# A change to a kernel

A Trainium2 kernel in raw Bass. Each change is traced through the code before it is run; then its result is given, and at the end why.

## The inputs

From the reference program:

~~~python
kernel_name = 'mk_audio_tower_d1_tok_audfeat512_r4_936d05'
~~~

The reference program's inputs, by name, type and shape:

~~~text
x: float32 [64, 32, 250]
L0_tok_W_ve: float32 [128, 32]
L0_tok_b_ve: float32 [128]
L0_tok_W_lin: float32 [128, 128]
L0_tok_b_lin: float32 [128]
L0_attn_w_qkv: float32 [384, 128]
L0_attn_w_out: float32 [128, 128]
L0_attn_b_out: float32 [128]
L0_ffn_attn_w: float32 [128, 1]
L0_ffn_attn_b: float32 [1]
L0_ffn_gate_w: float32 [128, 8]
L0_ffn_gate_b: float32 [8]
L0_ffn_w1: float32 [8, 128, 512]
L0_ffn_b1: float32 [8, 512]
L0_ffn_w2: float32 [8, 512, 128]
L0_ffn_b2: float32 [8, 128]
~~~

## The kernel

This version passes the check below. Parts that the changes do not touch are left out, as marked.

~~~python
import math
from contextlib import ExitStack
import numpy as np
import concourse.bass as bass
from concourse import mybir
F32 = mybir.dt.float32
BF16 = mybir.dt.bfloat16
U32 = mybir.dt.uint32
ALU = mybir.AluOpType
ACT = mybir.ActivationFunctionType
AX_X = mybir.AxisListType.X
B, C, T = 64, 32, 250
D = 128
NH, HD = 8, 16
E, HID, TOPK = 8, 512, 2
P = 125
NT = T // P
U = 4
G = B // U
HC = HID // D
VW = HD + 1
RING = 4
ALPHA = 0.1
LAMBDA = -math.log(0.9)
Q_SCALE = 1.0 / (math.sqrt(HD) * LAMBDA)
EPS = 1e-5
ROWS_DOT, ROWS_MAX = 3 * HD, 96
ROW_K, ROW_1, ROW_M = ROWS_MAX, ROWS_MAX + 1, ROWS_MAX + 2
ROWS_ALL = ROWS_MAX + 4
HG = 4
CG = D // HG
# ... lines 32 to 47 left out
    def __init__(self, first, u):
        self.first, self.u = first, u
    def plus(self, k):
        carry, u = divmod(self.u + k, U)
        return Row(self.first + U * carry if carry else self.first, u)
    @property
    def static(self):
        return isinstance(self.first, int)
    def count(self, each=1, upto=None):
        upto = each if upto is None else upto
        return self.first * each + (self.u * each + upto)
    @property
    def index(self):
        return self.first + self.u if self.u or self.static else self.first
    @property
    def exists(self):
        return not self.static or 0 <= self.first + self.u < B
    def after(self, k):
        return not self.static or self.first + self.u - k >= 0
def run_pipeline(eng, iteration):
    for i in range(-4, U):
        iteration(Row(0, 0).plus(i))
    with eng.Fori(U, B - 2 * U, U) as first:
        for u in range(U):
            iteration(Row(first, u))
    for i in range(B - 2 * U, B + 2):
        iteration(Row(0, 0).plus(i))
def dma_count(row, each):
    return 16 * each * (row.first // U + 1) if row.static else row.first * (16 * each // U) + 16 * each
def precedes_group(row, u):
    return row.exists and row.u == u and (not row.static or row.first + U < B)
def attention_phase(nc, h_all, xt_all, sg_all, consts, x, W_ve, W_lin_T, b_ve, b_lin, w_qkv_T,
                    w_out_T, b_out, attn_w, gate_w):
    with ExitStack() as ctx:
        def sb(name, shape, dt=F32):
            return ctx.enter_context(nc.sbuf_tensor(name, shape, dt))
        def sem(name):
            return ctx.enter_context(nc.semaphore(name))
        def bank(name):
            return ctx.enter_context(nc.psum_tensor(name, [D, 512], F32))
# ... lines 88 to 112 left out
        h_raw = sb("h_raw", [D, NT, D])
        h_in = sb("h_in", [D, NT, D])
        st1, st2 = sb("st1", [D, NT, 6]), sb("st2", [D, NT, 6])
        mv1, mv2 = sb("mv1", [D, NT, 2]), sb("mv2", [D, NT, 2])
        ve1, ve2 = sb("ve1", [D, 2, NT]), sb("ve2", [D, 2, NT])
        rs1, rs2 = sb("rs1", [D, 2, NT]), sb("rs2", [D, 2, NT])
        xn1, xn2 = sb("xn1", [D, NT, D]), sb("xn2", [D, NT, D])
        x1t = sb("x1t", [D, T])
        parts = sb("parts", [D, 4, T], BF16)
        v_sb = sb("v_sb", [D, RING, NT, NH, VW])
# ... lines 123 to 139 left out
        scratch = [nc.dram_tensor(f"scratch{i}", (4, D, T), BF16, kind="Internal").ap() for i in range(2)]
# ... lines 141 to 147 left out
        s_ends = sem("x_ends")
        (s_emb, s_hraw, s_hin, s_hres, s_st1, s_ag1, s_ve1, s_rp1, s_rs1, s_xn1, s_x1t, s_x1e, s_qk,
         s_qkh, s_qkl, s_v, s_vsb) = (sem(n) for n in (
            "embedded", "embedding_out", "bias_added", "residual_kept", "stats1", "aggr1", "var1",
# ... lines 152 to 156 left out
        (s_oev, s_oq, s_rec, s_on, s_ot, s_otb, s_prj, s_h2, s_st2, s_ag2, s_ve2, s_rp2, s_rs2, s_xn2,
         s_x2t, s_x2h, s_x2l, s_sg, s_sgo) = (sem(n) for n in (
            "o_out", "o_by_token", "recip", "o_normed", "o_turned", "o_turned_out", "o_projected",
            "h2_made", "stats2", "aggr2", "var2", "power2", "rstd2", "norm2", "norm2_turned",
            "norm2_hi", "norm2_lo", "router_product", "router_out"))
        def head(which, row, h, rows, lo, n):
            return stacks[0:rows, row.u, which, h, lo:lo + n]
        def x_group(group):
            return x.rearrange("(g q) c t -> g (q c) t", q=U)[group]
        def wide(a, n=NT):
            return a.rearrange("p (o d) -> p o d", o=1).broadcast_to([a.shape[0], n, a.shape[1]])
        block = ctx.enter_context(nc.Block())
        @block.sync
        def _(sp):
# ... lines 171 to 176 left out
            sp.dma_start(b_ve_col, b_ve.rearrange("(d o) -> d o", o=1)).then_inc(s_w, 16)
            sp.dma_start(b_lin_row, b_lin.partition_broadcast(D)).then_inc(s_w, 16)
            sp.dma_start(b_out_row[:], b_out.partition_broadcast(D)).then_inc(s_w, 16)
            sp.dma_start(w_q_raw, w_qkv_T[:, 0:D]).then_inc(s_w, 16)
            sp.dma_start(w_att[:, 1:3, :], w_qkv_T[:, D:3 * D].rearrange("p (a d) -> p a d", a=2)).then_inc(s_w, 16)
            sp.dma_start(w_att[:, 3, :], w_out_T).then_inc(s_w, 16)
            sp.dma_start(wrf[:, 0:1], attn_w).then_inc(s_w, 16)
            sp.dma_start(wrf[:, 1:1 + E], gate_w).then_inc(s_w, 16)
            sp.wait_ge(s_keep, 2 + 2 * RING)
            def max_rows(row):
                sp.wait_ge(s_mr, row.count())
                sp.dma_start(stacks[ROW_M:ROW_M + 2, row.u, 0, :, :].rearrange("r h (t p) -> r (h t) p", t=NT),
                             mxt[:]).then_inc(s_mrow[row.u], 16)
            def parts_out(row):
                sp.wait_ge(s_qkh, row.count())
                sp.wait_ge(s_qkl, row.count())
                sp.dma_start(scratch[row.u % 2].rearrange("g p t -> p g t"), parts[:]).then_inc(s_parts[row.u], 16)
            def stack(row):
                sp.wait_ge(s_parts[row.u], dma_count(row, 1))
                for which, to, first, n in ((0, 0, 0, 2), (1, 0, 2, 1), (0, 2, 1, 1), (1, 1, 2, 2)):
                    sp.dma_start(stacks[to * HD:(to + n) * HD, row.u, which, :, :],
                                 scratch[row.u % 2][first:first + n].rearrange("g (d h) t -> g d (h t)", d=HD)
                                 ).then_inc(s_stack[row.u], 16)
            def iteration(i):
                emb, new, nxt = i.plus(4), i.plus(3), i.plus(1)
                if new.exists:
                    parts_out(new)
                if nxt.exists:
                    max_rows(nxt)
                if new.exists:
                    stack(new)
                if precedes_group(emb, 0):
                    sp.wait_ge(s_diff, emb.first // U + 1)
                    sp.dma_start(x_raw[:], x_group(emb.first // U + 1)).then_inc(s_x, 16)
            run_pipeline(sp, iteration)
        @block.gpsimd
        def _(pool):
            pool.memset(power[:], -0.5).then_inc(s_pv, 1)
            pool.memset(v_sb[:], 1.0).then_inc(s_pv, 1)
            pool.wait_ge(s_pv, 2)
            pool.wait_ge(s_w, 16 * 10)
            pool.wait_ge(s_pw, 2)
            def embed_out(row):
                pool.wait_ge(s_hraw, row.count())
                if row.after(1):
                    pool.wait_ge(s_xn1, row.plus(-1).count(NT))
                    pool.wait_ge(s_hres, row.plus(-1).count())
                pool.tensor_tensor(h_in[0:P, :, :], h_raw[0:P, :, :], wide(bias_in[0:P, :]), ALU.add).then_inc(s_hin, 1)
            def keep_residual(row):
                pool.wait_ge(s_hin, row.count())
                pool.tensor_tensor(h_all[0:P, row.index, :].rearrange("p (t d) -> p t d", t=NT), h_in[0:P, :, :],
                                   wide(b_out_row[0:P, :]), ALU.add).then_inc(s_hres, 1)
            def deviation(row, ve, rs, s_var, s_pow, s_rs):
                pool.wait_ge(s_var, row.count(2))
                pool.tensor_tensor(rs[0:P, 0, :], ve[0:P, 0, :], power[0:P, :], ALU.pow).then_inc(s_pow, 1)
                pool.wait_ge(s_pow, row.count())
                pool.tensor_tensor(rs[0:P, 1, :], ve[0:P, 1, :], rs[0:P, 0, :], ALU.mult).then_inc(s_rs, 1)
            def iteration(i):
                emb, done = i.plus(4), i.plus(-2)
                if emb.exists:
                    embed_out(emb)
                if done.exists:
                    deviation(done, ve2, rs2, s_ve2, s_rp2, s_rs2)
                if emb.exists:
                    deviation(emb, ve1, rs1, s_ve1, s_rp1, s_rs1)
                    keep_residual(emb)
            run_pipeline(pool, iteration)
        @block.scalar
        def _(act):
            act.wait_ge(s_pv, 2)
            def embed_out(row):
                act.wait_ge(s_emb, row.count())
                if row.after(1):
                    act.wait_ge(s_hin, row.plus(-1).count())
                act.copy(h_raw[0:P, :, :].rearrange("p t d -> p (t d)"), ps_in[0:P, 0:NT * D]).then_inc(s_hraw, 1)
            def normed(row, src, rs, xn, s_rs, s_turned, s_done):
                act.wait_ge(s_rs, row.count())
                if row.after(1):
                    act.wait_ge(s_turned, row.plus(-1).count())
                for t in range(NT):
                    act.activation(xn[0:P, t, :], src(t), ACT.Identity, bias=rs[0:P, 1, t:t + 1],
                                   scale=rs[0:P, 0, t:t + 1]).then_inc(s_done, 1)
            def norm1_out(row):
                act.wait_ge(s_x1t, row.count())
                if row.after(1):
                    act.wait_ge(s_v, row.plus(-1).count())
                act.copy(x1t[:], ps_in[:, 0:T]).then_inc(s_x1e, 1)
            def qk_hi(row):
                act.wait_ge(s_qk, row.count())
                if row.after(1):
                    act.wait_ge(s_parts[(row.u - 1) % RING], dma_count(row.plus(-1), 1))
                act.copy(parts[:, 1:3, :], ps_qk[:, 0:2 * T].rearrange("p (a t) -> p a t", a=2)).then_inc(s_qkh, 1)
            def v_out(row):
                act.wait_ge(s_v, row.count())
                act.copy(v_sb[0:P, row.u, :, :, 0:HD],
                         ps_tail[0:P, 0:NT * D].rearrange("p (t h d) -> p t h d", t=NT, h=NH)).then_inc(s_vsb, 1)
            def exps(row, h):
                act.wait_ge(s_st, row.count(NH, h + 1))
                if h % HG == 0 and row.after(1):
                    act.wait_ge(s_pvp, row.plus(-1).count(2, h // HG + 1))
                act.activation(pt[0:P, h, :, :].rearrange("p a t -> p (a t)"),
                               ps_st[h % 2][0:P, 0:NT * T], ACT.Exp, scale=LAMBDA).then_inc(s_exp, 1)
            def max_out(row):
                act.wait_ge(s_mt, row.count())
                if row.after(1):
                    act.wait_ge(s_mrow[(row.u - 1) % RING], dma_count(row.plus(-1), 1))
                act.copy(mxt[:], ps_max[0:2 * NH * NT, :]).then_inc(s_mr, 1)
            def o_out(row, g):
                act.wait_ge(s_pvp, row.count(2, g + 1))
                if row.after(1):
                    act.wait_ge(s_oq, row.plus(-1).count())
                act.copy(o_sb[:, g, :], ps_o[:, 0:T]).then_inc(s_oev, 1)
            def o_turned_out(row):
                act.wait_ge(s_ot, row.count())
                if row.after(1):
                    act.wait_ge(s_prj, row.plus(-1).count())
                act.copy(ot[:], ps_tail[:, 0:T]).then_inc(s_otb, 1)
            def norm2_hi(row):
                act.wait_ge(s_x2t, row.count())
                act.copy(xt_all[:, row.index, 0, :], ps_qk[:, 0:T]).then_inc(s_x2h, 1)
            def iteration(i):
                emb, new, nxt, old, done = i.plus(4), i.plus(3), i.plus(1), i.plus(-1), i.plus(-2)
                for h in range(NH):
                    if i.exists:
                        exps(i, h)
                    if h == 1 and new.exists:
                        qk_hi(new)
                    if h == 1 and emb.exists:
                        embed_out(emb)
                    if h == 2 and old.exists:
                        o_out(old, 1)
                    if h == 2 and new.exists:
                        v_out(new)
                    if h == 3 and nxt.exists:
                        max_out(nxt)
                    if h == 3 and done.exists:
                        normed(done, lambda t: h_all[0:P, done.index, t * D:(t + 1) * D], rs2, xn2, s_rs2, s_x2t, s_xn2)
                    if h == 4 and emb.exists:
                        normed(emb, lambda t: h_in[0:P, t, :], rs1, xn1, s_rs1, s_x1t, s_xn1)
                    if h == 5 and done.exists:
                        norm2_hi(done)
                    if h == 5 and old.exists:
                        o_turned_out(old)
                    if h == 6 and i.exists:
                        o_out(i, 0)
                    if h == 6 and emb.exists:
                        norm1_out(emb)
            run_pipeline(act, iteration)
        @block.vector
        def _(dve):
            dve.memset(keep[:], 1.0 - ALPHA).then_inc(s_prep, 1)
            dve.memset(x_diff[:, 0:1], 0.0).then_inc(s_prep, 1)
            dve.memset(w_emb[:], 0.0).then_inc(s_prep, 1)
            dve.memset(ps_o[:, 0:T], 0.0).then_inc(s_prep, 1)
            dve.wait_ge(s_const, 32)
            dve.tensor_copy(identb[:], identf[:]).then_inc(s_keep, 1)
            dve.tensor_copy(diag[:].rearrange("p a t -> p (a t)"), const[:, D:D + NT * P]).then_inc(s_keep, 1)
            for which in range(2):
                at = D + NT * P + which * T
                for r in range(RING):
                    dve.tensor_copy(stacks[:, r, which, :, :], wide(const[:, at:at + T], NH)).then_inc(s_keep, 1)
            dve.wait_ge(s_w, 16 * 10)
            dve.tensor_scalar(w_att[:, 0, :], w_q_raw, Q_SCALE, None, ALU.mult).then_inc(s_wv, 1)
            dve.tensor_copy(wrh[:], wrf[:]).then_inc(s_wv, 1)
            dve.wait_ge(s_wv, 2)
            dve.tensor_tensor(wrl[:], wrf[:], wrh[:], ALU.subtract).then_inc(s_wv, 1)
            dve.tensor_scalar(b_ve_wide, identf[:], 0.0, b_ve_col, ALU.mult, ALU.add).then_inc(s_wv, 1)
            dve.wait_ge(s_pw, 1)
            dve.wait_ge(s_prep, 4)
            dve.tensor_tensor(bias_in[:], ps_in[:, D:2 * D], b_lin_row, ALU.add).then_inc(s_pw, 1)
            for q in range(U):
                r = slice(q * C, (q + 1) * C)
                dve.tensor_scalar(w_emb[r, q, :], ps_in[r, 0:D], ALPHA / 2, None, ALU.mult).then_inc(s_pw, 1)
            kept = keep[:].broadcast_to([D, T - 1])
            def differences(group):
                dve.wait_ge(s_x, group * 16 + 16)
                dve.tensor_tensor(x_diff[:, 1:T], x_raw[:, 1:T], x_raw[:, 0:T - 1], ALU.subtract).then_inc(s_diff, 1)
                dve.wait_ge(s_diff, group + 1)
                dve.tensor_scalar(starts[:], x_diff[:, 0:T:T - 1], 1.0 / ALPHA, None, ALU.mult).then_inc(s_ends, 1)
            def average_forward(group):
                dve.wait_ge(s_ends, group * 3 + 1)
                dve.tensor_tensor_scan(x_left[:, 1:T], kept, x_diff[:, 1:T], starts[:, 0:1],
                                       ALU.mult, ALU.add).then_inc(s_scan, 1)
                dve.tensor_copy(x_left[:, 0:1], starts[:, 0:1]).then_inc(s_ends, 1)
            def average_backward(group):
                dve.wait_ge(s_scan, group * 2 + 1)
                dve.tensor_tensor_scan(x_diff[:, T - 2::-1], kept, x_diff[:, T - 2::-1], starts[:, 1:2],
                                       ALU.mult, ALU.add).then_inc(s_scan, 1)
                dve.tensor_copy(x_diff[:, T - 1:T], starts[:, 1:2]).then_inc(s_ends, 1)
            def both_averages(group, last_row):
                dve.wait_ge(s_scan, group * 2 + 2)
                dve.wait_ge(s_ends, group * 3 + 3)
                if last_row is not None:
                    dve.wait_ge(s_emb, last_row.count())
                dve.tensor_tensor(x_sum[:], x_left[:], x_diff[:], ALU.add).then_inc(s_smooth, 1)
                dve.wait_ge(s_smooth, group * 2 + 1)
                dve.memset(x_diff[:, 0:1], 0.0).then_inc(s_smooth, 1)
            def score_max(row, h):
                dve.wait_ge(s_s, row.count(NH, h + 1))
                if h == 0 and row.after(1):
                    dve.wait_ge(s_ml, row.plus(-1).count())
                dve.tensor_reduce(mx[0:P, h * NT:(h + 1) * NT],
                                  ps_s[h % 2][0:P, 0:NT * T].rearrange("p (a t) -> p a t", a=NT),
                                  AX_X, ALU.max).then_inc(s_max, 1)
            def max_parts(row):
                dve.wait_ge(s_max, row.count(NH))
                if row.after(1):
                    dve.wait_ge(s_mt, row.plus(-1).count())
                dve.tensor_copy(mxp[0:P, 0, :], mx[0:P, :]).then_inc(s_mh, 1)
                dve.wait_ge(s_mh, row.count())
                dve.tensor_tensor(mxp[0:P, 1, :], mx[0:P, :], mxp[0:P, 0, :], ALU.subtract).then_inc(s_ml, 1)
            def stats(row, src, st, s_stat):
                for t in range(NT):
                    dve.bn_stats(st[0:P, t, :], src(t)).then_inc(s_stat, 1)
            def aggregate(row, st, mv, ve, s_agg, s_var):
                for t in range(NT):
                    dve.bn_aggr(mv[0:P, t, :], st[0:P, t, :]).then_inc(s_agg, 1)
                dve.wait_ge(s_agg, row.count(NT))
                dve.tensor_scalar(ve[0:P, 0, :], mv[0:P, :, 1], EPS, None, ALU.add).then_inc(s_var, 1)
                dve.tensor_scalar(ve[0:P, 1, :], mv[0:P, :, 0], -1.0, None, ALU.mult).then_inc(s_var, 1)
            def low(row, dst, psum, hi, s_hi, s_lo):
                dve.wait_ge(s_hi, row.count())
                dve.tensor_tensor(dst, psum, hi, ALU.subtract).then_inc(s_lo, 1)
            def o_normed(row):
                dve.wait_ge(s_oq, row.count())
                o = ps_tail[0:P, :].rearrange("p (t h d) -> p t h d", t=NT, h=NH)
                dve.reciprocal(o_rec[0:P, :, :], o[:, :, :, HD]).then_inc(s_rec, 1)
                dve.wait_ge(s_rec, row.count())
                rec = o_rec[0:P, :, :].rearrange("p t (h o) -> p t h o", o=1).broadcast_to([P, NT, NH, HD])
                dve.tensor_tensor(o_n[0:P, :, :, :], o[:, :, :, 0:HD], rec, ALU.mult).then_inc(s_on, 1)
            def residual(row):
                dve.wait_ge(s_prj, row.count())
                dve.wait_ge(s_hres, row.count())
                h = h_all[0:P, row.index, :]
                dve.tensor_tensor(h, ps_tail[0:P, 0:NT * D], h, ALU.add).then_inc(s_h2, 1)
            def router_out(row):
                dve.wait_ge(s_sg, row.count())
                dve.tensor_copy(sg_all[0:P, row.index, :, :].rearrange("p t e -> p (t e)"),
                                ps_o[0:P, 0:NT * (1 + E)]).then_inc(s_sgo, 1)
            differences(0)
            average_forward(0)
            average_backward(0)
            both_averages(0, None)
            def iteration(i):
                emb, new, mid, nxt, old, done = (i.plus(k) for k in (4, 3, 2, 1, -1, -2))
                for h in range(NH):
                    if h == 0 and done.exists:
                        dve.wait_ge(s_h2, done.count())
                    if h == 1 and done.exists:
                        dve.wait_ge(s_st2, done.count(NT))
                    if h == 3 and emb.exists:
                        dve.wait_ge(s_st1, emb.count(NT))
                    row, g = (nxt, NH - 1) if h == 0 else (mid, h - 1)
                    if row.exists:
                        score_max(row, g)
                    if h == 0 and nxt.exists:
                        max_parts(nxt)
                    if h == 0 and done.exists:
                        stats(done, lambda t: h_all[0:P, done.index, t * D:(t + 1) * D], st2, s_st2)
                    if h == 1 and done.exists:
                        aggregate(done, st2, mv2, ve2, s_ag2, s_ve2)
                    if h == 1 and new.exists:
                        low(new, parts[:, 0:4:3, :], ps_qk[:, 0:2 * T].rearrange("p (a t) -> p a t", a=2),
                            parts[:, 1:3, :], s_qkh, s_qkl)
                    if h == 2 and emb.exists:
                        dve.wait_ge(s_hin, emb.count())
                        stats(emb, lambda t: h_in[0:P, t, :], st1, s_st1)
                    if h == 3 and emb.exists:
                        aggregate(emb, st1, mv1, ve1, s_ag1, s_ve1)
                    if h == 4 and old.exists:
                        o_normed(old)
                    if h == 5 and done.exists:
                        low(done, xt_all[:, done.index, 1, :], ps_qk[:, 0:T], xt_all[:, done.index, 0, :],
                            s_x2h, s_x2l)
                    if h == 7 and old.exists:
                        residual(old)
                    if h == 7 and done.exists:
                        router_out(done)
                    if precedes_group(emb, U - 1):
                        group = emb.first // U + 1
                        if h == 2:
                            differences(group)
                        if h == 3:
                            average_forward(group)
                        if h == 5:
                            average_backward(group)
                        if h == 6:
                            both_averages(group, emb)
            run_pipeline(dve, iteration)
        @block.tensor
        def _(pe):
            pe.wait_ge(s_w, 16 * 10)
            pe.matmul(ps_in[:, 0:D], w_ve_wide, w_linT, start=True, stop=True)
            pe.wait_ge(s_wv, 4)
            pe.matmul(ps_in[:, D:2 * D], b_ve_wide, w_linT, start=True, stop=True).then_inc(s_pw, 1)
            pe.wait_ge(s_pw, 2 + U)
            pe.wait_ge(s_keep, 2 + 2 * RING)
            def embed(row):
                if row.u == 0:
                    pe.wait_ge(s_smooth, row.first // U * 2 + 1)
                if row.after(1):
                    pe.wait_ge(s_x1e, row.plus(-1).count())
                for t in range(NT):
                    last = pe.matmul(ps_in[0:P, t * D:(t + 1) * D], x_sum[:, t * P:(t + 1) * P],
                                     w_emb[:, row.u, :], start=True, stop=True)
                last.then_inc(s_emb, 1)
            def turn(dst, src):
                for t in range(NT):
                    last = pe.transpose(dst[:, t * P:(t + 1) * P], src(t), identf[0:P, 0:P])
                return last
            def turn_norm1(row):
                if row.after(3):
                    pe.wait_ge(s_mr, row.plus(-3).count())
                pe.wait_ge(s_xn1, row.count(NT))
                turn(ps_in, lambda t: xn1[0:P, t, :]).then_inc(s_x1t, 1)
            def qk(row):
                pe.wait_ge(s_x1e, row.count())
                if row.after(6):
                    pe.wait_ge(s_x2l, row.plus(-6).count())
                elif row.after(1):
                    pe.wait_ge(s_qkl, row.plus(-1).count())
                for a in range(2):
                    last = pe.matmul(ps_qk[:, a * T:(a + 1) * T], w_att[:, a, :], x1t[:], start=True, stop=True)
                last.then_inc(s_qk, 1)
            def values(row):
                if row.after(5):
                    pe.wait_ge(s_h2, row.plus(-5).count())
                elif row.after(1):
                    pe.wait_ge(s_vsb, row.plus(-1).count())
                for t in range(NT):
                    last = pe.matmul(ps_tail[0:P, t * D:(t + 1) * D], x1t[:, t * P:(t + 1) * P], w_att[:, 2, :],
                                     start=True, stop=True)
                last.then_inc(s_v, 1)
            def scores(row, h):
                if h == 0:
                    pe.wait_ge(s_stack[row.u], dma_count(row, 4))
                if h >= 2 or row.after(1):
                    pe.wait_ge(s_max, row.count(NH, h - 1))
                for t in range(NT):
                    last = pe.matmul(ps_s[h % 2][0:P, t * T:(t + 1) * T], head(0, row, h, ROWS_MAX, t * P, P),
                                     head(1, row, h, ROWS_MAX, 0, T), start=True, stop=True)
                last.then_inc(s_s, 1)
            def turn_max(row):
                pe.wait_ge(s_ml, row.count())
                if row.plus(3).exists:
                    pe.wait_ge(s_hraw, row.plus(3).count())
                else:
                    pe.wait_ge(s_mr, row.plus(-1).count())
                pe.transpose(ps_max[0:2 * NH * NT, :], mxp[0:P, :, :].rearrange("p a h -> p (a h)"),
                             identb[0:P, 0:P]).then_inc(s_mt, 1)
            def scores_t(row, h):
                if h == 0:
                    pe.wait_ge(s_mrow[row.u], dma_count(row, 1))
                if h >= 2 or row.after(1):
                    pe.wait_ge(s_exp, row.count(NH, h - 1))
                for t in range(NT):
                    dst = ps_st[h % 2][0:P, t * T:(t + 1) * T]
                    pe.matmul(dst, head(1, row, h, ROWS_ALL, t * P, P), head(0, row, h, ROWS_ALL, 0, T),
                              start=True, stop=True)
                    last = pe.matmul(dst[:, t * P:(t + 1) * P], identb[0:P, 0:P], diag[0:P, t, :],
                                     start=False, stop=True, skip_group_check=True)
                last.then_inc(s_st, 1)
            def weigh(row, g):
                pe.wait_ge(s_exp, row.count(NH, HG * (g + 1)))
                if g == 0:
                    pe.wait_ge(s_vsb, row.count())
                    if row.after(1):
                        pe.wait_ge(s_oev, row.plus(-1).count(2))
                elif row.after(2):
                    pe.wait_ge(s_sgo, row.plus(-2).count())
                else:
                    pe.wait_ge(s_oev, row.count(2, 1))
                for k in range(NT):
                    for j in range(HG):
                        last = pe.matmul(ps_o[CG * j:CG * j + VW, 0:T],
                                         v_sb[0:P, row.u, k, HG * g + j, :], pt[0:P, HG * g + j, k, :],
                                         start=(k == 0), stop=(k == NT - 1))
                last.then_inc(s_pvp, 1)
            def turn_to_tokens(row):
                if row.plus(4).exists:
                    pe.wait_ge(s_vsb, row.plus(4).count())
                else:
                    pe.wait_ge(s_h2, row.plus(-1).count())
                pe.wait_ge(s_oev, row.count(2))
                for t in range(NT):
                    for g in range(2):
                        last = pe.transpose(ps_tail[0:P, (2 * t + g) * D:(2 * t + g + 1) * D],
                                            o_sb[:, g, t * P:(t + 1) * P], identf[:])
                last.then_inc(s_oq, 1)
            def turn_o(row):
                pe.wait_ge(s_on, row.count())
                turn(ps_tail, lambda t: o_n[0:P, t, :, :].rearrange("p h d -> p (h d)")).then_inc(s_ot, 1)
            def project(row):
                pe.wait_ge(s_otb, row.count())
                for t in range(NT):
                    last = pe.matmul(ps_tail[0:P, t * D:(t + 1) * D], ot[:, t * P:(t + 1) * P], w_att[:, 3, :],
                                     start=True, stop=True)
                last.then_inc(s_prj, 1)
            def turn_norm2(row):
                if row.plus(5).exists:
                    pe.wait_ge(s_qkl, row.plus(5).count())
                pe.wait_ge(s_xn2, row.count(NT))
                turn(ps_qk, lambda t: xn2[0:P, t, :]).then_inc(s_x2t, 1)
            def router(row):
                if row.plus(2).exists:
                    pe.wait_ge(s_oev, row.plus(2).count(2, 1))
                else:
                    pe.wait_ge(s_sgo, row.plus(-1).count())
                pe.wait_ge(s_x2l, row.count())
                for t in range(NT):
                    dst = ps_o[0:P, t * (1 + E):(t + 1) * (1 + E)]
                    for n, (part, w) in enumerate(((0, wrh), (0, wrl), (1, wrh))):
                        last = pe.matmul(dst, xt_all[:, row.index, part, t * P:(t + 1) * P], w[:],
                                         start=(n == 0), stop=(n == 2))
                last.then_inc(s_sg, 1)
            def iteration(i):
                emb, new, mid, nxt, old, done = (i.plus(k) for k in (4, 3, 2, 1, -1, -2))
                for h in range(NH):
                    if i.exists:
                        scores_t(i, h)
                    row, g = (nxt, NH - 1) if h == 0 else (mid, h - 1)
                    if row.exists:
                        scores(row, g)
                    if h == 0 and new.exists:
                        qk(new)
                    if h == 0 and emb.exists:
                        embed(emb)
                    if h == 1 and old.exists:
                        weigh(old, 1)
                    if h == 2 and new.exists:
                        values(new)
                    if h == 2 and nxt.exists:
                        turn_max(nxt)
                    if h == 3 and old.exists:
                        turn_to_tokens(old)
                    if h == 4 and i.exists:
                        weigh(i, 0)
                    if h == 4 and done.exists:
                        turn_norm2(done)
                    if h == 5 and old.exists:
                        turn_o(old)
                    if h == 6 and emb.exists:
                        turn_norm1(emb)
                    if h == 7 and old.exists:
                        project(old)
                    if h == 7 and done.exists:
                        router(done)
            run_pipeline(pe, iteration)
def experts_phase(nc, h_all, xt_all, sg_all, consts, attn_b, gate_b, w1, b1, w2, b2, out):
    with ExitStack() as ctx:
        def sb(name, shape, dt=F32):
            return ctx.enter_context(nc.sbuf_tensor(name, shape, dt))
        def sem(name):
            return ctx.enter_context(nc.semaphore(name))
        def bank(name):
            return ctx.enter_context(nc.psum_tensor(name, [D, 512], F32))
        ps_h = [bank(f"ps_h{i}") for i in range(4)]
        ps_e = [bank(f"ps_e{i}") for i in range(2)]
        ps_y = bank("ps_y")
        ps_r = bank("ps_r")
        const = sb("const2", [D, D])
        identf = const[:]
        w1s = sb("w1s", [D, E, 2, HID], BF16)
        w2s = sb("w2s", [D, E, 2, HC, D], BF16)
        w1f = sb("w1f", [D, 2, HID])
        w2f = sb("w2f", [D, 2, HC, D])
        b1f = sb("b1f", [E, HID])
        b2f = sb("b2f", [E, D])
        attn_b_col = sb("attn_b_col", [B, 1])
        gate_b_row = sb("gate_b_row", [B, E])
        ones = sb("ones", [D, D])
        iota = sb("iota", [B, E])
        tok = sb("tok", [B, T])
        tok_e = sb("tok_e", [B, T])
        tok_w = sb("tok_w", [B, T])
        small = sb("small", [B, 16])
        tok_wt = sb("tok_wt", [D, NT, B])
        pooled = sb("pooled", [D, NT, B, E])
        logit = sb("logit", [B, E])
        gate_e = sb("gate_e", [B, E])
        gate = sb("gate", [B, E])
        top = sb("top", [B, 8])
        top_i = sb("top_i", [B, 8], U32)
        top_f = sb("top_f", [B, TOPK])
        weight = sb("weight", [B, TOPK])
        spread = sb("spread", [B, TOPK, B])
        onehot = sb("onehot", [B, TOPK, E])
        onehot_t = sb("onehot_t", [E, TOPK * B])
        chosen = sb("chosen", [1, B * TOPK], U32)
        weight_bc = sb("weight_bc", [D, TOPK, B])
        b1_sel = sb("b1_sel", [D, HC, TOPK, B])
        b2_sel = sb("b2_sel", [D, TOPK, B])
        hid = sb("hid", [D, TOPK, HC, T])
        hid_h = sb("hid_h", [D, TOPK, HC, T], BF16)
        hid_l = sb("hid_l", [D, TOPK, HC, T], BF16)
        eo = sb("eo", [D, TOPK, T])
        y0 = sb("y0", [D, T])
        y = sb("y", [D, T])
        out_sb = sb("out_sb", [D, NT * D])
        s_c, s_cast = sem("router_constants"), sem("experts_split")
        s_w = [sem(f"expert_weights{i}") for i in range(2)]
        s_wh, s_cast_ones, s_oh = sem("expert_hi"), sem("router_fills"), sem("choice_spread")
        s_r, s_rv, s_ra, s_idx = sem("router_pe"), sem("router_dve"), sem("router_act"), sem("chosen_ready")
        s_h, s_hid, s_hh, s_hl = sem("hidden"), sem("hidden_gelu"), sem("hidden_hi"), sem("hidden_lo")
        s_e, s_eo, s_y, s_yt, s_o, s_w_out = (sem(n) for n in (
            "expert_out", "expert_gelu", "weighted", "weighted_turned", "out_ready", "out_written"))
        block = ctx.enter_context(nc.Block())
        @block.sync
        def _(sp):
            sp.dma_start(const[:], consts[:, 0:D]).then_inc(s_c, 16)
            sp.dma_start(attn_b_col[:], attn_b.partition_broadcast(B)).then_inc(s_c, 16)
            sp.dma_start(gate_b_row[:], gate_b.partition_broadcast(B)).then_inc(s_c, 16)
            sp.dma_start(b1f[:], b1).then_inc(s_c, 16)
            sp.dma_start(b2f[:], b2).then_inc(s_c, 16)
            for e in range(E):
                if e >= 2:
                    sp.wait_ge(s_cast, 2 * (e - 1))
                sp.dma_start(w1f[:, e % 2, :], w1[e]).then_inc(s_w[e % 2], 16)
                sp.dma_start(w2f[:, e % 2, :, :], w2[e].rearrange("(c p) o -> p c o", p=D)).then_inc(s_w[e % 2], 16)
            sp.wait_ge(s_rv, 16)
            sp.dma_start(chosen[:], top_i[:, 0:TOPK]).then_inc(s_idx, 16)
            with sp.Fori(0, B, 1) as b:
                sp.wait_ge(s_o, b + 1)
                sp.dma_start(out[b].rearrange("(t p) d -> p t d", p=P),
                             out_sb[0:P, :].rearrange("p (t d) -> p t d", t=NT)).then_inc(s_w_out, 16)
            sp.wait_ge(s_w_out, 16 * B)
        @block.gpsimd
        def _(pool):
            pool.memset(ones[:], 1.0).then_inc(s_cast_ones, 1)
            for e in range(E):
                pool.memset(iota[:, e:e + 1], float(e))
            pool.memset(small[:, 8:9], 0.0).then_inc(s_cast_ones, 1)
        @block.scalar
        def _(act):
            act.wait_ge(s_rv, 2)
            act.activation(tok_e[:], tok[:], ACT.Exp, bias=small[:, 0:1], accum_out=small[:, 1:2]).then_inc(s_ra, 1)
            act.wait_ge(s_rv, 9)
            act.activation(gate_e[:], logit[:], ACT.Exp, bias=small[:, 3:4], accum_out=small[:, 4:5]).then_inc(s_ra, 1)
            def hidden(b, k, s):
                if not isinstance(b, int) or b > 0:
                    act.wait_ge(s_hl, s - 1)
                for half in range(2):
                    act.wait_ge(s_h, s * 2 + half + 1)
                    for j in range(2):
                        c = 2 * half + j
                        last = act.activation(hid[:, k, c, :], ps_h[2 * k + half][:, j * T:(j + 1) * T], ACT.Gelu,
                                              bias=b1_sel[:, c, k, at(b)])
                    last.then_inc(s_hid, 1)
            def output(b, k, s):
                act.wait_ge(s_e, s + 1)
                if not isinstance(b, int) or b > 0:
                    act.wait_ge(s_y, s - 1)
                act.activation(eo[:, k, :], ps_e[k][:, 0:T], ACT.Gelu, bias=b2_sel[:, k, at(b)]).then_inc(s_eo, 1)
            act.wait_ge(s_rv, 19)
            run_steps(act, hidden, output)
        @block.vector
        def _(dve):
            def split(e):
                dve.wait_ge(s_w[e % 2], 32 * (e // 2 + 1))
                dve.tensor_copy(w1s[:, e, 0, :], w1f[:, e % 2, :]).then_inc(s_wh, 1)
                dve.tensor_copy(w2s[:, e, 0, :, :], w2f[:, e % 2, :, :]).then_inc(s_wh, 1)
                dve.wait_ge(s_wh, 2 * (e + 1))
                dve.tensor_tensor(w1s[:, e, 1, :], w1f[:, e % 2, :], w1s[:, e, 0, :], ALU.subtract).then_inc(s_cast, 1)
                dve.tensor_tensor(w2s[:, e, 1, :, :], w2f[:, e % 2, :, :], w2s[:, e, 0, :, :],
                                  ALU.subtract).then_inc(s_cast, 1)
            dve.wait_ge(s_c, 16 * 5)
            dve.wait_ge(s_cast_ones, 2)
# ... lines 744 to 795 left out
            def hidden(b, k, s):
                dve.wait_ge(s_hid, s * 2 + 2)
                if not isinstance(b, int) or b > 0:
                    dve.wait_ge(s_e, s - 1)
                dve.tensor_copy(hid_h[:, k, :, :], hid[:, k, :, :]).then_inc(s_hh, 1)
                dve.wait_ge(s_hh, s + 1)
                dve.tensor_tensor(hid_l[:, k, :, :], hid[:, k, :, :], hid_h[:, k, :, :], ALU.subtract).then_inc(s_hl, 1)
            def output(b, k, s):
                dve.wait_ge(s_eo, s + 1)
                if k == 0:
                    if not isinstance(b, int) or b > 0:
                        dve.wait_ge(s_y, s)
                    dve.tensor_scalar(y0[:], eo[:, 0, :], weight_bc[:, 0, at(b)], None, ALU.mult).then_inc(s_y, 1)
                    return
                dve.wait_ge(s_y, s)
                if not isinstance(b, int) or b > 0:
                    dve.wait_ge(s_yt, b)
                dve.scalar_tensor_tensor(y[:], eo[:, 1, :], weight_bc[:, 1, at(b)], y0[:], ALU.mult,
                                         ALU.add).then_inc(s_y, 1)
            def finish(b):
                dve.wait_ge(s_yt, b + 1)
                if not isinstance(b, int) or b > 0:
                    dve.wait_ge(s_w_out, 16 * b)
                dve.tensor_tensor(out_sb[0:P, :], ps_y[0:P, 0:NT * D], h_all[0:P, b, :], ALU.add).then_inc(s_o, 1)
# ... lines 820 to 853 left out
            def load_choices(s, n):
                place = chosen[0:1, s:s + n] if isinstance(s, int) else chosen[0:1, bass.ds(s, n)]
                return nc.values_load_multi_w_load_instructions(
                    place, engines=[mybir.EngineType.PE], min_val=0, max_val=E - 1,
                    skip_runtime_bounds_check_because="they are max_index's places among E columns")[1]
            def hidden(b, k, s, e):
                if not isinstance(b, int) or b > 0:
                    pe.wait_ge(s_hid, s * 2 - 2)
                for half in range(2):
                    for j in range(2):
                        c = 2 * half + j
                        dst = ps_h[2 * k + half][:, j * T:(j + 1) * T]
                        for n, (wp, xp) in enumerate(((0, 0), (0, 1), (1, 0))):
                            last = pe.matmul(dst, w1s[:, e, wp, c * D:(c + 1) * D], xt_all[:, b, xp, :],
                                             start=(n == 0), stop=(n == 2))
                    last.then_inc(s_h, 1)
            def output(b, k, s, e):
                pe.wait_ge(s_hl, s + 1)
                if not isinstance(b, int) or b > 0:
                    pe.wait_ge(s_eo, s - 1)
                for c in range(HC):
                    for n, (wp, part) in enumerate(((0, hid_h), (0, hid_l), (1, hid_h))):
                        last = pe.matmul(ps_e[k][:, 0:T], w2s[:, e, wp, c, :], part[:, k, c, :],
                                         start=(c == 0 and n == 0), stop=(c == HC - 1 and n == 2))
                last.then_inc(s_e, 1)
            def finish(b):
                pe.wait_ge(s_y, b * 2 + 2)
                if not isinstance(b, int) or b > 0:
                    pe.wait_ge(s_o, b)
                for t in range(NT):
                    last = pe.transpose(ps_y[0:P, t * D:(t + 1) * D], y[:, t * P:(t + 1) * P], identf)
                last.then_inc(s_yt, 1)
            run_steps(pe, hidden, output, finish, load_choices)
def at(i):
    return slice(i, i + 1) if isinstance(i, int) else bass.ds(i, 1)
def run_steps(eng, hidden, output, finish=None, load_choices=None):
    def chosen(s, n):
        return [(e,) for e in load_choices(s, n)] if load_choices is not None else [()] * n
    def row(b, first=False, last=False):
        e = chosen(b * 2, TOPK if last else 2 * TOPK)
        for k in range(TOPK):
            if not last:
                hidden(b + 1, k, b * 2 + 2 + k, *e[TOPK + k])
            output(b, k, b * 2 + k, *e[k])
            if k == 0 and finish is not None and not first:
                finish(b - 1)
# ... lines 900 to 908 left out
def bass_audio_tower(nc, consts, x, W_ve, W_lin_T, b_ve, b_lin, w_qkv_T, w_out_T, b_out,
                     attn_w, attn_b, gate_w, gate_b, w1, b1, w2, b2, out):
    with ExitStack() as ctx:
        h_all = ctx.enter_context(nc.sbuf_tensor("h_all", [D, B, NT * D], F32))
        xt_all = ctx.enter_context(nc.sbuf_tensor("xt_all", [D, B, 2, T], BF16))
        sg_all = ctx.enter_context(nc.sbuf_tensor("sg_all", [D, B, NT, 1 + E], F32))
        attention_phase(nc, h_all, xt_all, sg_all, consts, x, W_ve, W_lin_T, b_ve, b_lin, w_qkv_T,
                        w_out_T, b_out, attn_w, gate_w)
        experts_phase(nc, h_all, xt_all, sg_all, consts, attn_b, gate_b, w1, b1, w2, b2, out)
_INS = ["x", "W_ve", "W_lin_T", "b_ve", "b_lin", "w_qkv_T", "w_out_T", "b_out", "attn_w", "attn_b",
        "gate_w", "gate_b", "w1", "b1", "w2", "b2"]
def kernel(x, L0_tok_W_ve, L0_tok_b_ve, L0_tok_W_lin, L0_tok_b_lin, L0_attn_w_qkv, L0_attn_w_out,
# ... lines 921 to 936 left out
    for name, a in laid_out.items():
        a = np.ascontiguousarray(a)
        arrays[f"in_{name}"] = a
        args.append(nc.dram_tensor(f"in_{name}", a.shape, mybir.dt.from_np(a.dtype), kind="ExternalInput").ap())
    args.append(nc.dram_tensor("out_h", (B, T, D), F32, kind="ExternalOutput").ap())
# ... lines 942 to 945 left out
~~~

## The check

Each version is built for the chip and then run in the instruction-level simulator with its race detector on. The run must end, and the outputs must be finite and agree with the reference within bounds. A version can fail by a data race, a semaphore race, a deadlock, NaN or inf, wrong values, a read of memory that it has not written, or a refusal by the build. The simulator fills memory that was never written with NaN and refuses most reads of bytes that still belong to an earlier tile. The race detector takes semaphore waits and drains, with what follows from them, as order. Queue order serves between TensorE's matmuls and transposes, except in the row-tile case below; on another engine it does not order a compute instruction's write after an earlier compute instruction's read, whatever the distance. It also counts as data races, when nothing orders them, two engines on one PSUM bank and 32-partition quadrant, reads included; two matmuls from different row tiles of one tiling mode into one bank and quadrant; and two Pool instructions in which different Q7 cores both read or both write the same 16 partitions, the cores being counted from each operand's start partition. A wait on an engine's compute instruction covers its earlier compute instructions. Most reads of SBUF or PSUM bytes last written under another tensor's name are refused, padding included.

## Change 1, to the kernel above

~~~diff
--- before.py
+++ after.py
@@ -301,24 +301,24 @@
                         exps(i, h)
                     if h == 1 and new.exists:
                         qk_hi(new)
-                    if h == 1 and emb.exists:
+                    if h == 2 and emb.exists:
                         embed_out(emb)
-                    if h == 2 and old.exists:
+                    if h == 3 and old.exists:
                         o_out(old, 1)
-                    if h == 2 and new.exists:
+                    if h == 3 and new.exists:
                         v_out(new)
-                    if h == 3 and nxt.exists:
-                        max_out(nxt)
                     if h == 3 and done.exists:
                         normed(done, lambda t: h_all[0:P, done.index, t * D:(t + 1) * D], rs2, xn2, s_rs2, s_x2t, s_xn2)
-                    if h == 4 and emb.exists:
-                        normed(emb, lambda t: h_in[0:P, t, :], rs1, xn1, s_rs1, s_x1t, s_xn1)
+                    if h == 4 and nxt.exists:
+                        max_out(nxt)
                     if h == 5 and done.exists:
                         norm2_hi(done)
-                    if h == 5 and old.exists:
-                        o_turned_out(old)
+                    if h == 5 and emb.exists:
+                        normed(emb, lambda t: h_in[0:P, t, :], rs1, xn1, s_rs1, s_x1t, s_xn1)
                     if h == 6 and i.exists:
                         o_out(i, 0)
+                    if h == 6 and old.exists:
+                        o_turned_out(old)
                     if h == 6 and emb.exists:
                         norm1_out(emb)
             run_pipeline(act, iteration)
@@ -424,7 +424,7 @@
                         dve.wait_ge(s_h2, done.count())
                     if h == 1 and done.exists:
                         dve.wait_ge(s_st2, done.count(NT))
-                    if h == 3 and emb.exists:
+                    if h == 4 and emb.exists:
                         dve.wait_ge(s_st1, emb.count(NT))
                     row, g = (nxt, NH - 1) if h == 0 else (mid, h - 1)
                     if row.exists:
@@ -435,17 +435,17 @@
                         stats(done, lambda t: h_all[0:P, done.index, t * D:(t + 1) * D], st2, s_st2)
                     if h == 1 and done.exists:
                         aggregate(done, st2, mv2, ve2, s_ag2, s_ve2)
-                    if h == 1 and new.exists:
+                    if h == 2 and new.exists:
                         low(new, parts[:, 0:4:3, :], ps_qk[:, 0:2 * T].rearrange("p (a t) -> p a t", a=2),
                             parts[:, 1:3, :], s_qkh, s_qkl)
-                    if h == 2 and emb.exists:
+                    if h == 3 and emb.exists:
                         dve.wait_ge(s_hin, emb.count())
                         stats(emb, lambda t: h_in[0:P, t, :], st1, s_st1)
-                    if h == 3 and emb.exists:
+                    if h == 4 and emb.exists:
                         aggregate(emb, st1, mv1, ve1, s_ag1, s_ve1)
-                    if h == 4 and old.exists:
+                    if h == 5 and old.exists:
                         o_normed(old)
-                    if h == 5 and done.exists:
+                    if h == 6 and done.exists:
                         low(done, xt_all[:, done.index, 1, :], ps_qk[:, 0:T], xt_all[:, done.index, 0, :],
                             s_x2h, s_x2l)
                     if h == 7 and old.exists:
@@ -456,7 +456,7 @@
                         group = emb.first // U + 1
                         if h == 2:
                             differences(group)
-                        if h == 3:
+                        if h == 4:
                             average_forward(group)
                         if h == 5:
                             average_backward(group)
@@ -599,21 +599,21 @@
                         scores(row, g)
                     if h == 0 and new.exists:
                         qk(new)
-                    if h == 0 and emb.exists:
+                    if h == 1 and emb.exists:
                         embed(emb)
-                    if h == 1 and old.exists:
+                    if h == 1 and new.exists:
+                        values(new)
+                    if h == 2 and old.exists:
                         weigh(old, 1)
-                    if h == 2 and new.exists:
-                        values(new)
-                    if h == 2 and nxt.exists:
+                    if h == 3 and nxt.exists:
                         turn_max(nxt)
-                    if h == 3 and old.exists:
+                    if h == 4 and old.exists:
                         turn_to_tokens(old)
-                    if h == 4 and i.exists:
+                    if h == 5 and done.exists:
+                        turn_norm2(done)
+                    if h == 5 and i.exists:
                         weigh(i, 0)
-                    if h == 4 and done.exists:
-                        turn_norm2(done)
-                    if h == 5 and old.exists:
+                    if h == 6 and old.exists:
                         turn_o(old)
                     if h == 6 and emb.exists:
                         turn_norm1(emb)
~~~

### Trace

1. Hunks.
 - ACT: `embed_out(emb)` h1→h2; `o_out(old, 1)` and `v_out(new)` h2→h3; `max_out(nxt)` h3→h4; `normed(emb)` h4→h5, after `norm2_hi`; `o_turned_out(old)` h5→h6, between `o_out(i, 0)` and `norm1_out`.
 - DVE: the s_st1 pre-wait and `aggregate(emb)` h3→h4; `low(new)` h1→h2; `stats(emb)` h2→h3; `o_normed(old)` h4→h5; `low(done)` h5→h6; `average_forward` h3→h4.
 - PE: `embed(emb)` h0→h1; `values(new)` h2→h1; `weigh(old, 1)` h1→h2; `turn_max` h2→h3; `turn_to_tokens` h3→h4; `turn_norm2` now ahead of `weigh(i, 0)`, both at h5; `turn_o` h5→h6. No wait text, shape or index changes.

2. The one reversal on PE: `values(new)` now precedes `weigh(old, 1)`. v_sb has RING = 4 slots and new = old + 4, so at i=1 new=4 and old=0 share slot 0. `v_out` waits only `act.wait_ge(s_v, row.count())`, and that increment formerly came after the weigh that reads slot 0. Now it comes before it. Does anything else hold `v_out(4)` behind `weigh(0, 1)`? On ACT at h=3, `o_out(old, 1)` precedes it and carries `act.wait_ge(s_pvp, row.plus(-1 ...` no: the line is `act.wait_ge(s_pvp, row.count(2, g + 1))`, which for row 0, g=1 is s_pvp ≥ 2, the increment on the last matmul of `weigh(0, 1)`. ACT has passed that wait before issuing `v_out(4)`. At i=0 old does not exist and slot 3 is fresh. In the Fori both always exist; at i=60, new=63 and old=59 both exist. From i=61 there is no `v_out`. With those two ACT blocks in this order the slot is protected.

3. ps_tail. In iteration i: `values(new)` PE h1, `v_out` ACT h3, `turn_to_tokens(old)` PE h4, `o_normed` DVE h5, `turn_o` PE h6, `o_turned_out` ACT h6, `project` PE h7, `residual` DVE h7. Can the earlier `values` overwrite ps_tail before the previous residual? It waits `s_h2, row.plus(-5).count()`; row i+3 less 5 is i−2, the residual of iteration i−1. Rows 0 to 4 see no earlier old row and use s_vsb. `turn_to_tokens` waits s_vsb of old+4 = new, then `s_oev, row.count(2)`, both ACT h3. At i=61 old=60 falls to s_h2 of row 59. Each next step waits s_oq, s_on, s_ot, s_otb, s_prj, so no two engines share the bank.

4. x1t. `qk(new)` at h0 and `values(new)` at h1 read it. `norm1_out(emb)` at ACT h6 waits `s_v` of emb−1 = new. Order kept.

5. ps_in, and ps_max with it as far as the waits suggest (its declaration is in lines 88 to 112, left out). `embed(emb)` waits s_x1e of emb−1; `embed_out` waits s_emb; `turn_max(nxt)` waits s_hraw of nxt+3 = emb, ACT h2; `max_out` ACT h4 waits s_mt; `turn_norm1(emb)` waits s_mr of emb−3 = nxt, and s_xn1. When emb is gone, at i=60, `turn_max(61)` waits s_mr of row 60; was row 63's `norm1_out` finished? `qk(63)` at h0 of the same iteration waited `s_x1e, row.count()` for row 63. So the bank is free there too.

6. ps_qk and parts. `qk(new)` h0, `qk_hi` h1, `low(new)` h2 waiting s_qkh, `turn_norm2(done)` waiting s_qkl of done+5 = new, `norm2_hi`, `low(done)` waiting s_x2h. The next `qk` waits s_x2l of row−6, which is done. With no new row, may `turn_norm2(62)` overwrite while `low(61)` reads? `router(61)` at h7 of the iteration before waited `s_x2l, row.count()`; DVE meets that low at h6, ahead of it. parts is rewritten by `qk_hi` only after s_parts, and `low` follows s_qkh. SP's `stack(new)` refills slot old: it comes after s_qkh, hence after `qk` at h0, which follows `scores_t(old, 7)`.

7. ps_o, o_sb and pt. `weigh(old, 1)` waits s_sgo of i−3, DVE h7 of the iteration before. `o_out(old, 1)` follows it by s_pvp; `weigh(i, 0)` waits s_oev of old count 2; `router(done)` waits s_oev of i, first half. `o_out(i, 0)` overwrites o_sb half 0 and waits s_oq of old, PE h4. `exps(i, 4)` waits s_pvp for `weigh(old, 1)`, now PE h2, so pt's second half is safe.

8. Statistics buffers. `normed(emb)` at h5 waits s_rs1 from Pool, fed by `aggregate(emb)` DVE h4. ve1 and mv1 are rewritten after `dve.wait_ge(s_hin, emb.count())`, still ahead at h3; Pool's `embed_out(emb)` behind s_hin waited s_xn1 of the previous row, so rs1 and ve1 have been read. For rs2 with no emb, Pool waits s_ve2(done), which follows residual(done), project, and ACT `o_turned_out(done)` in the earlier iteration at h6; that stands after `normed(done−1)` at h3. Good. `bn_aggr(emb)` still has the s_st1 wait at the head of the same h.

9. Averages. `average_forward` at h4 waits s_ends 3g+1 from `differences` at h2; `average_backward` at h5 waits s_scan 2g+1, after h4; `both_averages` at h6 waits s_scan 2g+2, s_ends 3g+3 and s_emb of emb, PE h1. Group order on DVE is unchanged, so semaphore counts stay.

10. Is there a cycle? A steady iteration, by what each slot needs:
 - PE h1 embed and values need earlier iterations. PE h2 weigh likewise. ACT h2 `embed_out` needs PE h1.
 - PE h3 `turn_max` needs DVE h0 and ACT h2; `scores_t(i, 3)`, which ACT h3 needs, is issued before it, and ACT h2 needs only `scores_t(i, 2)`.
 - DVE h2 `low(new)` needs ACT h1. DVE h3 stats needs Pool, which needs ACT h2; `score_max(mid, 2)` needs PE h3 before `turn_max`.
 - ACT h3 needs PE h1, h2 and Pool's rs2, whose queue runs embed_out(emb) first (ACT h2), then DVE h1's variance.
 - PE h4 `turn_to_tokens` needs ACT h3. ACT h4 `max_out` needs PE h3. DVE h4 needs PE h4's scores, issued first.
 - PE h5 needs ACT h3 and DVE h2. DVE h5 `o_normed` needs PE h4. ACT h5 needs PE h5 and DVE h4 through Pool.
 - PE h6 `turn_o` needs DVE h5; then `turn_norm1` needs ACT h4 and h5. ACT h6 needs PE h5, then turn_o, then turn_norm1, the same order as PE's. DVE h6 needs ACT h5.
 - PE h7 project needs ACT h6, router needs DVE h6 and ACT h6; DVE h7 follows.
 - SP's `max_rows(nxt)` waits ACT h4, then `stack(new)`; their readers are PE of the next iteration, h0 and h1.
 Every edge goes to an earlier slot, or to an earlier place within the slot. No cycle appears, and missing rows at the ends only drop work.

11. Weighing. No operand, shape or allocation changed, so the build has nothing new to refuse. The riskiest new access is `v_out(new)` writing the slot `weigh(old, 1)` reads, and `act.wait_ge(s_pvp, row.count(2, g + 1))` in the `o_out(old, 1)` just ahead closes it. The forecast is a pass; the residual doubt is the bank declarations left out.

Verdict before the run: it passes the check (chance of passing: 94 in 100).

### Result

The version passed the check.

## Why change 1 passed

A near version failed with a data race:

~~~text
RaceCondition: Single-core race (core 0)
WRITE(v_sb) without proper synchronization with prior op READ(v_sb) which is PE instruction #151, but this WRITE is only synchronized with PE instructions through #148.
Prior Instruction I-3010 :  PE Matmult wait:S[o_out]>=1 out=[dt.float32@ps_o_set:[[512, 17], [1, 250]]] in=[dt.float32@pt_set+2000:[[4000, 125], [1, 250]], dt.float32@v_sb_set+68:[[1088, 125], [1, 17]]] start_tensor_calc=True stop_tensor_calc=False tile_size=(128, 32) tile_position=(0, 0) 
Current Instruction I-675 : ACT TensorCopy wait:S[v_product]>=5 out=[dt.float32@v_sb_set:[[1088, 125], [17, 16], [1, 16]]] in=[dt.float32@ps_tail_set:[[512, 125], [1, 256]]]  update:S[v_out]++1
~~~

From that version to this one:

~~~diff
--- before.py
+++ after.py
@@ -304,8 +304,8 @@
                     if h == 2 and emb.exists:
                         embed_out(emb)
-                    if h == 2 and new.exists:
-                        v_out(new)
                     if h == 3 and old.exists:
                         o_out(old, 1)
+                    if h == 3 and new.exists:
+                        v_out(new)
                     if h == 3 and done.exists:
                         normed(done, lambda t: h_all[0:P, done.index, t * D:(t + 1) * D], rs2, xn2, s_rs2, s_x2t, s_xn2)
@@ -610,5 +610,5 @@
                     if h == 4 and old.exists:
                         turn_to_tokens(old)
-                    if h == 4 and done.exists:
+                    if h == 5 and done.exists:
                         turn_norm2(done)
                     if h == 5 and i.exists:
~~~

The easiest thing to break was `v_sb`, which has RING = 4 slots. `v_out(new)` writes the slot of row new − 4 = old, which `weigh(old, 1)` reads on TensorE.

Before the change `values(new)` followed `weigh(old, 1)` on PE. The wait `act.wait_ge(s_v, row.count())` in `v_out` therefore also covered that read. Now `values(new)` comes first, and `s_v` says nothing about the weigh.

What still orders the pair is the `s_st` wait of `exps(i, 3)` and, after it, `o_out(old, 1)`, issued on ACT just before `v_out(new)` at h 3. Its `act.wait_ge(s_pvp, row.count(2, g + 1))` is met only by the last matmul of `weigh(old, 1)`.

The near version issues `v_out(new)` at h 2, ahead of that wait. Its message shows `v_out` of row 4 (`S[v_product]>=5`) against a matmul reading `v_sb_set+68`, which is head 4 of slot 0, hence `weigh(0, 1)`. The synchronization ends at PE #148 and the reader is #151. #148 is likely the last `scores_t(1, 2)` matmul that `exps(1, 2)` waited for, with two `scores` matmuls between.

The deciding rule is the check's: a write needs a wait or a drain, with what follows from them, that covers the earlier read, and the message applies it. The architecture page agrees that engines are ordered only through semaphores.

On a chip. No chip run of this version is shown, and a pass in the simulator leaves that open.

The trace in hindsight. The forecast was right. Step 2 decided it, by naming the `s_pvp` wait in `o_out(old, 1)` as one that holds `v_out(4)` behind `weigh(0, 1)`; the near version's message confirms that pair.

Two statements are false. Step 2, "The one reversal on PE": there is at least one more, since `turn_norm2(done)` also moved ahead of `weigh(i, 0)`, as step 1 says. Step 3, "Rows 0 to 4 see no earlier old row and use s_vsb": rows 1 to 4 do, but row 0 fails `row.after(1)` too and takes neither wait.

Neither changes the verdict. Steps 5 and 11 rested on bank declarations left out; the pass settles that doubt for the simulator only.

To carry over. When a producer is moved ahead of the last reader of a ring slot on its own queue, the producer's semaphore stops covering that reader. Find the other wait on the overwriting engine that covers the reader, and check that it is issued before the overwrite.
